# A change to a kernel

A Trainium2 kernel in Tile for eight cores. Each change is traced through the code before it is run; then its result is given, and at the end why.

## The inputs

From the reference program:

~~~python
kernel_name = 'mk_flamingo_gated_d1_seqx_r8_662c69'
~~~

The reference program's inputs, by name, type and shape, before any split over the cores:

~~~text
x: bfloat16 [16, 128, 256]
ctx_2048: bfloat16 [16, 128, 256]
g_xattn: bfloat16 [1]
g_ffn: bfloat16 [1]
L0_xattn_Wq: bfloat16 [256, 256]
L0_xattn_bq: bfloat16 [256]
L0_xattn_Wkv: bfloat16 [256, 512]
L0_xattn_bkv: bfloat16 [512]
L0_xattn_Wp: bfloat16 [256, 256]
L0_xattn_bp: bfloat16 [256]
L0_ffn_router_w: bfloat16 [32, 256]
L0_ffn_expert_bias: bfloat16 [32]
L0_ffn_gate_w: bfloat16 [32, 128, 256]
L0_ffn_up_w: bfloat16 [32, 128, 256]
L0_ffn_down_w: bfloat16 [32, 256, 128]
L0_ffn_shared_gate_w: bfloat16 [128, 256]
L0_ffn_shared_up_w: bfloat16 [128, 256]
L0_ffn_shared_down_w: bfloat16 [256, 128]
~~~

## The kernel

This version passes the check below.

~~~python
import math
import concourse.bass as bass
from concourse import mybir
from concourse.masks import make_identity
F32 = mybir.dt.float32
F16 = mybir.dt.float16
BF = mybir.dt.bfloat16
AF = mybir.ActivationFunctionType
ALU = mybir.AluOpType
AX = mybir.AxisListType
ALLC = ("core_a", "core_b", "hbm")
MAGIC = 12582912.0
LN255 = math.log(255.0)
LN255_HI = 5.5390625
GROUPS = [list(range(8))]
def input_shard_spec():
    return {
        "x": (ALLC, None, None),
        "ctx_2048": (ALLC, None, None),
        "L0_ffn_gate_w": (ALLC, None, None),
        "L0_ffn_up_w": (ALLC, None, None),
        "L0_ffn_down_w": (ALLC, None, None),
    }
def kernel(tc, ins, outs):
    nc = tc.nc
    V, S, G, T = nc.vector, nc.scalar, nc.gpsimd, nc.tensor
    out = outs[0]
    ins = {k: v[:] for k, v in ins.items()}
    with tc.sbuf_pool(name="cst", bufs=1) as cst, tc.sbuf_pool(name="wk", bufs=1) as wk:
        ms = tc.manual_schedule()
        ms.__enter__()
        pk_cm = tc.sbuf_pool(name="pk", bufs=1)
        pk = pk_cm.__enter__()
        ctx_sb = pk.tile([128, 2, 256], BF, name="ctx_sb")
        x_sb = cst.tile([128, 2, 256], BF, name="x_sb")
        wq = pk.tile([128, 2, 256], BF, name="wq")
        wkv = pk.tile([128, 2, 512], BF, name="wkv")
        wp = cst.tile([128, 4, 256], BF, name="wp")
        brow = cst.tile([1, 1024], BF, name="brow")
        gg = cst.tile([128, 2], BF, name="gg")
        rw = cst.tile([32, 256], BF, name="rw")
        eb = cst.tile([1, 32], BF, name="eb")
        wge = pk.tile([128, 5, 256], BF, name="wge")
        wue = pk.tile([128, 5, 256], BF, name="wue")
        wde = pk.tile([128, 5, 2, 128], BF, name="wde")
        nc.sync.dma_start(out=ctx_sb[:], in_=ins["ctx_2048"].rearrange("t p c -> p t c"))
        nc.scalar.dma_start(out=wkv[:], in_=ins["L0_xattn_Wkv"].rearrange("(k p) n -> p k n", p=128))
        nc.sync.dma_start(out=brow[0:1, 0:512], in_=ins["L0_xattn_bkv"][None, :])
        nc.scalar.dma_start(out=x_sb[:], in_=ins["x"].rearrange("t p c -> p t c"))
        nc.sync.dma_start(out=brow[0:1, 512:768], in_=ins["L0_xattn_bq"][None, :])
        nc.sync.dma_start(out=wq[:], in_=ins["L0_xattn_Wq"].rearrange("(k p) n -> p k n", p=128))
        nc.sync.dma_start(out=gg[:, 0:1], in_=ins["g_xattn"][None, :].to_broadcast([128, 1]))
        nc.sync.dma_start(out=gg[:, 1:2], in_=ins["g_ffn"][None, :].to_broadcast([128, 1]))
        nc.sync.dma_start(out=wge[:, 0:4, :], in_=ins["L0_ffn_gate_w"].rearrange("e i d -> i e d"))
        nc.sync.dma_start(out=wue[:, 0:4, :], in_=ins["L0_ffn_up_w"].rearrange("e i d -> i e d"))
        for e in range(4):
            nc.sync.dma_start(out=wde[:, e, :, :], in_=ins["L0_ffn_down_w"][e].rearrange("(b p) i -> p b i", p=128))
        nc.sync.dma_start(out=wge[:, 4, :], in_=ins["L0_ffn_shared_gate_w"])
        nc.sync.dma_start(out=wue[:, 4, :], in_=ins["L0_ffn_shared_up_w"])
        nc.sync.dma_start(out=wde[:, 4, :, :], in_=ins["L0_ffn_shared_down_w"].rearrange("(b p) i -> p b i", p=128))
        nc.sync.dma_start(out=rw[:], in_=ins["L0_ffn_router_w"])
        nc.sync.dma_start(out=eb[:], in_=ins["L0_ffn_expert_bias"][None, :])
        nc.sync.dma_start(out=brow[0:1, 768:1024], in_=ins["L0_xattn_bp"][None, :])
        idb = cst.tile([128, 128], BF, name="idb")
        idh = cst.tile([128, 128], F16, name="idh")
        make_identity(nc, idb[:])
        ones_b = cst.tile([128, 128], BF, name="ones_b")
        V.memset(ones_b[:], 1.0)
        ones_r = cst.tile([1, 256], BF, name="ones_r")
        V.memset(ones_r[:], 1.0)
        ones_f = cst.tile([128, 32], F32, name="ones_f")
        V.memset(ones_f[:], 1.0)
        neg1024 = cst.tile([128, 1], F16, name="neg1024")
        V.memset(neg1024[:], -1024.0)
        eps5 = cst.tile([128, 1], F32, name="eps5")
        V.memset(eps5[:], 1e-5)
        kstA = pk.tile([128, 2, 16, 32], F16, name="kstA")
        kstB = pk.tile([128, 2, 16, 32], F16, name="kstB")
        qst1 = pk.tile([128, 2, 16, 32], F16, name="qst1")
        qstA = pk.tile([128, 2, 16, 32], F16, name="qstA")
        qstB = cst.tile([128, 2, 16, 32], F16, name="qstB")
        wvp = pk.tile([128, 2, 16, 32], BF, name="wvp")
        bvp = pk.tile([1, 16, 32], BF, name="bvp")
        V.memset(kstB[:], 0.0)
        V.memset(kstB[:, :, :, 16:20], 1.0)
        G.memset(bvp[:], 0.0)
        G.memset(wvp[:], 0.0)
        V.memset(wp[:], 0.0)
        for j in range(4):
            nc.sync.dma_start(
                out=wp[32 * j : 32 * j + 16, :, :],
                in_=ins["L0_xattn_Wp"].rearrange("(g j d) n -> j d g n", g=4, j=4)[j],
            )
        ctxT = pk.tile([128, 2, 256], BF, name="ctxT")
        xT = pk.tile([128, 2, 256], BF, name="xT")
        vT = pk.tile([128, 4, 256], F32, name="vT")
        vd = pk.tile([128, 4, 256], F16, name="vd")
        vmine = cst.tile([128, 512], F16, name="vmine")
        vall = cst.tile([128, 8 * 512 + 16], F16, name="vall")
        vm1 = cst.tile([128, 4], F32, name="vm1")
        vm8 = cst.tile([128, 8, 4], F32, name="vm8")
        kmine = [cst.tile([128, 512], F16, name=f"kmine{g}") for g in range(4)]
        kall = [cst.tile([128, 8, 512], F16, name=f"kall{g}") for g in range(4)]
        qT1 = cst.tile([128, 4, 256], F16, name="qT1")
        qTA = cst.tile([128, 4, 256], F16, name="qTA")
        wmine = cst.tile([128, 4 * 768], BF, name="wmine")
        wsh = cst.tile([128, 768], BF, name="wsh")
        wall = cst.tile([128, 8, 4 * 768], BF, name="wall")
        rwT = cst.tile([128, 2, 32], BF, name="rwT")
        wsum = pk.tile([128, 512], F32, name="wsum")
        atH = cst.tile([128, 4, 256], F16, name="atH")
        atL = cst.tile([128, 4, 256], F16, name="atL")
        lsv = cst.tile([128, 4], F32, name="lsv")
        scq = cst.tile([128, 32], F32, name="scq")
        V.memset(vall[:, 4096:4112], 0.0)
        stats = wk.tile([128, 2, 6], F32, name="stats")
        mv = wk.tile([128, 2, 2], F32, name="mv")
        lnv = wk.tile([128, 2], F32, name="lnv")
        rstd = wk.tile([128, 2], F32, name="rstd")
        nmean = wk.tile([128, 2], F32, name="nmean")
        nmr = wk.tile([128, 2], F32, name="nmr")
        cvl = wk.tile([128, 4], F32, name="cvl")
        cv8 = wk.tile([128, 8, 4], F32, name="cv8")
        nmagic = wk.tile([128, 1], F32, name="nmagic")
        tg = cst.tile([128, 2], F32, name="tg")
        vmx = wk.tile([128, 4], F32, name="vmx")
        vrs = wk.tile([128, 4], F32, name="vrs")
        magic = wk.tile([128, 1], F32, name="magic")
        y_sb = [cst.tile([128, 256], BF, name=f"y_sb{t}") for t in range(2)]
        y_all = [cst.tile([128, 8, 256], BF, name=f"y_all{t}") for t in range(2)]
        x2 = [cst.tile([128, 256], F32, name=f"x2_{t}") for t in range(2)]
        hT = [cst.tile([128, 2, 128], F16, name=f"hT{t}") for t in range(2)]
        ebb = cst.tile([128, 32], F32, name="ebb")
        mhalf = cst.tile([128, 1], F32, name="mhalf")
        pbc = [cst.tile([128, 32, 128], F16, name=f"pbc{t}") for t in range(2)]
        pdr = [tc.dram_tile([32, 128], F16, name=f"pdr{t}") for t in range(2)]
        coll = tc.collective(
            replica_groups=GROUPS,
            shared_outs=[vm8[:], cv8[:], vall[:, 0:4096], wall[:]] + [k_[:] for k_ in kall] + [y_[:] for y_ in y_all],
            sems=10,
        )
        cc = coll.__enter__()
        def th(t):
            return t.rearrange("p t h d -> p (t h) d")
        def bc16(sc):
            return sc.unsqueeze(2).to_broadcast([128, 32, 16])
        pa_cm = tc.psum_pool(name="pa", bufs=1)
        pa = pa_cm.__enter__()
        def bank(shape, dtype):
            return pa.tile(shape, dtype, name="st", bufs=4)
        def s1_bank(shape, dtype):
            return pa.tile(shape, dtype, name="s1", bufs=3)
        S.preload_act_table_set("natural_log_exp_and_others")
        pt = bank([128, 2, 256], BF)
        for k in range(2):
            for t in range(2):
                T.transpose(pt[:, k, t * 128 : t * 128 + 128], ctx_sb[:, t, k * 128 : k * 128 + 128], idb[:])
        V.tensor_copy(ctxT[:], pt[:])
        psk = bank([128, 2, 256], F32)
        for t in range(2):
            for k in range(2):
                T.matmul(psk[:, t, :], ctxT[:, k, t * 128 : t * 128 + 128], wkv[:, k, 0:256], start=(k == 0), stop=False)
            T.matmul(psk[:, t, :], ones_r[0:1, 0:128], brow[0:1, 0:256], start=False, stop=True)
        V.tensor_copy(idh[:], idb[:])
        for t in range(2):
            V.bn_stats(stats[:, t, :], x_sb[:, t, :])
            V.bn_aggr(mv[:, t, :], stats[:, t, :])
        V.tensor_scalar(nmean[:], mv[:, :, 0], -1.0, None, op0=ALU.mult)
        S.activation(lnv[:], mv[:, :, 1], AF.Ln, bias=eps5[:], scale=1.0)
        S.activation(rstd[:], lnv[:], AF.Exp, scale=-0.5)
        ptx = bank([128, 2, 256], BF)
        for k in range(2):
            for t in range(2):
                T.transpose(ptx[:, k, t * 128 : t * 128 + 128], x_sb[:, t, k * 128 : k * 128 + 128], idb[:])
        S.copy(xT[:], ptx[:])
        psw = bank([128, 512], F32)
        for k in range(2):
            T.matmul(psw[:, 0:256], ones_b[:], wq[:, k, :], start=(k == 0), stop=(k == 1))
        T.matmul(psw[:, 256:512], ones_r[0:1, 0:128], brow[0:1, 512:768], start=True, stop=True)
        S.copy(wsum[:], psw[:])
        qc = pk.tile([128, 2, 256], F32, name="qc")
        G.tensor_tensor(nmr[:], nmean[:], rstd[:], op=ALU.mult)
        for t in range(2):
            G.tensor_scalar(qc[:, t, :], wsum[:, 0:256], nmr[:, t : t + 1], 0.0, op0=ALU.mult, op1=ALU.add)
        G.tensor_tensor(qc[:], qc[:], wsum[:, 256:512].unsqueeze(1).to_broadcast([128, 2, 256]), op=ALU.add)
        psq = bank([128, 2, 256], F32)
        for t in range(2):
            for k in range(2):
                T.matmul(psq[:, t, :], xT[:, k, t * 128 : t * 128 + 128], wq[:, k, :], start=(k == 0), stop=(k == 1))
        def quant_rows(src, tag):
            am = pk.tile([128, 32], F32, name="am" + tag)
            sc = pk.tile([128, 32], F32, name="sc" + tag)
            rs = pk.tile([128, 32], F32, name="rs" + tag)
            t1 = pk.tile([128, 32, 16], F32, name="t1" + tag)
            s3 = src.rearrange("p t (h d) -> p (t h) d", d=16)
            V.tensor_reduce(am[:], s3, op=ALU.max, axis=AX.X, apply_absolute_value=True)
            V.tensor_scalar(sc[:], am[:], 1.0 / 127.0, 1e-8, op0=ALU.mult, op1=ALU.max)
            V.reciprocal(rs[:], sc[:])
            V.tensor_tensor(t1[:], s3, bc16(rs[:]), op=ALU.mult)
            V.tensor_scalar(t1[:], t1[:], MAGIC, MAGIC, op0=ALU.add, op1=ALU.subtract)
            return t1, sc
        t1k, sck = quant_rows(psk[:], "k")
        kd = pk.tile([128, 32, 16], F32, name="kd")
        V.tensor_tensor(kd[:], t1k[:], bc16(sck[:]), op=ALU.mult)
        S.copy(th(kstA[:])[:, :, 0:16], kd[:])
        G.tensor_copy(th(kstB[:])[:, :, 0:16], kd[:])
        qf = pk.tile([128, 2, 256], F32, name="qf")
        for t in range(2):
            V.scalar_tensor_tensor(qf[:, t, :], psq[:, t, :], rstd[:, t : t + 1], qc[:, t, :], op0=ALU.mult, op1=ALU.add)
        V.tensor_tensor(th(kstA[:])[:, :, 16:32], kd[:], th(kstA[:])[:, :, 0:16], op=ALU.subtract)
        G.tensor_copy(wvp[:, :, :, 0:16], wkv[:, :, 256:512].rearrange("p k (h d) -> p k h d", d=16))
        G.tensor_copy(bvp[0:1, :, 0:16], brow[0:1, 256:512].rearrange("p (h d) -> p h d", d=16))
        G.memset(qstB[:], 0.0)
        G.memset(qstB[:, :, :, 18], LN255_HI)
        G.memset(qstB[:, :, :, 19], LN255 - LN255_HI)
        G.memset(magic[:], MAGIC)
        G.memset(nmagic[:], -MAGIC)
        def k_piece(g):
            ptk = s1_bank([128, 512], F16)
            for i, st in enumerate((kstA, kstB)):
                for t in range(2):
                    T.transpose(
                        ptk[:, i * 256 + t * 128 : i * 256 + t * 128 + 128],
                        st[:, t, 4 * g : 4 * g + 4, :].rearrange("p h d -> p (h d)"),
                        idh[:],
                    )
            S.copy(kmine[g][:], ptk[:])
            cc.remote_dma_broadcast_einops(kall[g][:], kmine[g][:], remote_sem=cc.sems[1 + g], repeat="R p f -> S p R f")
        k_piece(0)
        psv = [bank([128, 2, 256], F32) for _ in range(2)]
        for g in range(4):
            wv = [wvp[:, k, 4 * g : 4 * g + 4, :].rearrange("p h d -> p (h d)") for k in range(2)]
            for k in range(2):
                T.matmul(psv[g // 2][:, g % 2, :], wv[k], ctxT[:, k, :], start=(k == 0), stop=False)
            T.matmul(
                psv[g // 2][:, g % 2, :],
                bvp[0:1, 4 * g : 4 * g + 4, :].rearrange("p h d -> p (h d)"),
                ones_r[0:1, :],
                start=False,
                stop=True,
            )
        t1q, sq_ = quant_rows(qf[:], "q")
        S.copy(th(qst1[:])[:, :, 0:16], t1q[:])
        V.tensor_copy(th(qst1[:])[:, :, 16:32], t1q[:])
        V.tensor_scalar(scq[:], sq_[:], 0.25, None, op0=ALU.mult)
        for j in range(2):
            V.tensor_reduce(vm1[:, 2 * j : 2 * j + 2], psv[j][:], op=ALU.max, axis=AX.X, apply_absolute_value=True)
        cc.remote_dma_broadcast_einops(vm8[:], vm1[:], remote_sem=cc.sems[0], repeat="R p f -> S p R f")
        qd = pk.tile([128, 32, 16], F32, name="qd")
        for g in range(1, 4):
            k_piece(g)
        def q_transposes(st, dst):
            ptq = bank([128, 4, 256], F16)
            for g in range(4):
                for t in range(2):
                    T.transpose(
                        ptq[:, g, t * 128 : t * 128 + 128],
                        st[:, t, 4 * g : 4 * g + 4, :].rearrange("p h d -> p (h d)"),
                        idh[:],
                    )
                if g == 0:
                    S.copy(dst[:, 0, :], ptq[:, 0, :])
            S.copy(dst[:, 1:4, :], ptq[:, 1:4, :])
        q_transposes(qst1, qT1)
        for j in range(2):
            S.copy(vT[:, 2 * j : 2 * j + 2, :], psv[j][:])
        def q_rest1():
            G.tensor_tensor(qd[:], t1q[:], bc16(scq[:]), op=ALU.mult)
            for h_ in range(2):
                S.copy(th(qstA[:])[:, :, 16 * h_ : 16 * h_ + 16], qd[:])
            G.tensor_tensor(th(qstB[:])[:, :, 0:16], qd[:], th(qstA[:])[:, :, 0:16], op=ALU.subtract)
        def q_rest2():
            q_transposes(qstA, qTA)
        def v_scale():
            cc.wait_inc(cc.sems[0], 16, acquire=[vm8[:]])
            V.tensor_reduce(vmx[:], vm8[:].rearrange("p r c -> p c r"), op=ALU.max, axis=AX.X)
            V.tensor_scalar(vmx[:], vmx[:], 1.0 / 127.0, 1e-8, op0=ALU.mult, op1=ALU.max)
            V.reciprocal(vrs[:], vmx[:])
            for g in range(4):
                G.tensor_scalar(vT[:, g, :], vT[:, g, :], vrs[:, g : g + 1], MAGIC, op0=ALU.mult, op1=ALU.add)
            for g in range(4):
                S.activation(vd[:, g, :], vT[:, g, :], AF.Identity, bias=nmagic[:], accum_out=cvl[:, g : g + 1])
            S.activation(lsv[:], vmx[:], AF.Ln)
        def v_send():
            ptv = bank([128, 2, 4, 4, 32], F16)
            for t in range(2):
                for g in range(4):
                    T.transpose(ptv[:, t, g].rearrange("p h d -> p (h d)"), vd[:, g, t * 128 : t * 128 + 128], idh[:])
            S.copy(
                vmine[:].rearrange("p (a d) -> p a d", d=16), ptv[:].rearrange("p t g h d -> p (t g h) d")[:, :, 0:16]
            )
            cc.remote_dma_broadcast_einops(
                vall[:, 0:4096].rearrange("p (r f) -> p r f", r=8), vmine[:], remote_sem=cc.sems[5], repeat="R p f -> S p R f"
            )
            cc.remote_dma_broadcast_einops(cv8[:], cvl[:], remote_sem=cc.sems[9], repeat="R p f -> S p R f")
        def w_prep(e):
            pw = bank([128, 768], BF)
            for b in range(2):
                T.transpose(pw[:, b * 128 : b * 128 + 128], wge[:, e, b * 128 : b * 128 + 128], idb[:])
                T.transpose(pw[:, 256 + b * 128 : 384 + b * 128], wue[:, e, b * 128 : b * 128 + 128], idb[:])
                T.transpose(pw[:, 512 + b * 128 : 640 + b * 128], wde[:, e, b, :], idb[:])
            dst = wmine[:, e * 768 : e * 768 + 768] if e < 4 else wsh[:]
            S.copy(dst, pw[:])
        def w_send():
            cc.remote_dma_broadcast_einops(wall[:], wmine[:], remote_sem=cc.sems[6], repeat="R p f -> S p R f")
            prw = bank([128, 2, 32], BF)
            for k in range(2):
                T.transpose(prw[:, k, :], rw[:, k * 128 : k * 128 + 128], idb[0:32, 0:32])
            S.copy(rwT[:], prw[:])
        def gates1():
            G.tensor_scalar(tg[:], gg[:], -2.0, 80.0, op0=ALU.mult, op1=ALU.min)
            S.activation(tg[:], tg[:], AF.Exp)
            G.tensor_scalar(tg[:], tg[:], 1.0, 1.0, op0=ALU.mult, op1=ALU.add)
        def gates2():
            V.reciprocal(tg[:], tg[:])
            G.tensor_scalar(tg[:], tg[:], 2.0, -1.0, op0=ALU.mult, op1=ALU.add)
        cv = wk.tile([128, 4], F32, name="cv")
        qms, reds, accs, ers = {}, {}, {}, {}
        blocks = [(t, g) for t in range(2) for g in range(4)]
        units = [(t, g, qu, hl) for t, g in blocks for qu in range(4) for hl in range(4)]
        def s1_mm(u):
            t, g, qu, hl = units[u]
            rows = slice(32 * hl, 32 * hl + 32)
            ps = s1_bank([128, 512], F32)
            T.matmul(
                ps[:],
                qT1[rows, g, t * 128 : t * 128 + 128],
                kall[g][rows, 2 * qu : 2 * qu + 2, 0:256],
                start=True,
                stop=True,
                tile_position=(32 * hl, 0),
            )
            return ps
        def s1_red(u, ps):
            t, g, qu, hl = units[u]
            if u % 16 == 0:
                reds[t, g] = wk.tile([128, 4, 4], F32, name="red", bufs=2)
            V.tensor_reduce(reds[t, g][:, hl, qu : qu + 1], ps[:], op=ALU.max, axis=AX.X)
            if u % 16 == 15:
                nm = wk.tile([128, 4], F32, name="nm", bufs=2)
                V.tensor_reduce(nm[:], reds[t, g][:], op=ALU.max, axis=AX.X, negate=True)
                hs = slice(4 * g, 4 * g + 4)
                G.tensor_tensor(nm[:], nm[:], scq[:, t * 16 + 4 * g : t * 16 + 4 * g + 4], op=ALU.mult)
                G.tensor_copy(qstB[:, t, hs, 16], nm[:])
                G.tensor_tensor(qstB[:, t, hs, 17], nm[:], qstB[:, t, hs, 16], op=ALU.subtract)
                pend.append((t, g))
        pend = []
        def qm_flush():
            while pend:
                t, g = pend.pop(0)
                qms[t, g] = wk.tile([128, 128], F16, name="qm", bufs=3)
                ptm = bank([128, 128], F16)
                T.transpose(ptm[:], qstB[:, t, 4 * g : 4 * g + 4, :].rearrange("p h d -> p (h d)"), idh[:])
                S.copy(qms[t, g][:], ptm[:])
        def cv_fin():
            cc.wait_inc(cc.sems[9], 16, acquire=[cv8[:]])
            V.tensor_reduce(cv[:], cv8[:].rearrange("p r c -> p c r"), op=ALU.add, axis=AX.X)
            V.tensor_scalar(cv[:], cv[:], -1024.0, None, op0=ALU.mult)
        later, act_q = [], []
        acc = pa.tile([128, 256], F32, name="acc")
        def pv(t, g, q4, part):
            e, r = ers[t, g, q4]
            for kk in (2 * part, 2 * part + 1):
                kt = q4 * 4 + kk
                for hl in range(4):
                    v0 = kt * 256 + 16 * (4 * g + hl)
                    T.matmul(
                        acc[32 * hl : 32 * hl + 32, 0:128],
                        vall[:, v0 : v0 + 32],
                        r[:, hl, kk * 128 : kk * 128 + 128],
                        start=(kt == 0),
                        stop=(kt == 15),
                        tile_position=(0, 32 * hl),
                        skip_group_check=True,
                    )
            for kk in (2 * part, 2 * part + 1):
                kt = q4 * 4 + kk
                for hl in range(4):
                    T.matmul(
                        acc[32 * hl : 32 * hl + 32, 128:256],
                        ones_f[:],
                        e[:, hl, kk * 128 : kk * 128 + 128],
                        start=False,
                        stop=(kt == 15),
                        tile_position=(0, 32 * hl),
                        skip_group_check=True,
                    )
            if q4 == 3 and part == 1:
                ls = ab.tile([128, 128], F32, name="ls", bufs=2)
                rc = ab.tile([128, 128], F32, name="rc", bufs=2)
                ov = ab.tile([128, 128], F32, name="ov", bufs=2)
                tq = slice(t * 128, t * 128 + 128)
                asb = ab.tile([128, 256], F32, name="asb", bufs=2)
                S.copy(asb[:], acc[:])
                act_q.append(lambda: S.activation(ls[:], asb[:, 128:256], AF.Ln))
                act_q.append(lambda: S.activation(ov[:], asb[:, 0:128], AF.Identity, bias=cv[:, g : g + 1]))
                def last():
                    S.activation(rc[:], ls[:], AF.Exp, scale=-1.0, bias=lsv[:, g : g + 1])
                    later.append(lambda: G.tensor_tensor(ov[:], ov[:], rc[:], op=ALU.mult))
                    later.append(lambda: G.tensor_copy(atH[:, g, tq], ov[:]))
                    later.append(lambda: G.tensor_tensor(atL[:, g, tq], ov[:], atH[:, g, tq], op=ALU.subtract))
                act_q.append(last)
        def mid_hops(t, mbank):
            P = {}
            if t == 0:
                G.memset(mhalf[:], -0.5)
            tq = slice(t * 128, t * 128 + 128)
            def wtile(shape, dtype, name):
                P[name] = wk.tile(shape, dtype, name=name + str(t))
                return P[name]
            def h0():
                pso = mbank([128, 256], F32)
                P["pso"] = pso
                for g in range(4):
                    T.matmul(pso[:], atH[:, g, tq], wp[:, g, :], start=(g == 0), stop=False)
                    T.matmul(pso[:], atL[:, g, tq], wp[:, g, :], start=False, stop=False)
                T.matmul(pso[:], ones_r[0:1, 0:128], brow[0:1, 768:1024], start=False, stop=True)
                if t == 0:
                    pbe = mbank([128, 32], F32)
                    T.matmul(pbe[:], ones_r[0:1, 0:128], eb[:], start=True, stop=True)
                    V.tensor_copy(ebb[:], pbe[:])
            def h1():
                st2 = wtile([128, 6], F32, "st2")
                mv2 = wtile([128, 2], F32, "mv2")
                rs2 = wtile([128, 1], F32, "rs2")
                hf = wtile([128, 256], F32, "hf")
                hh = wtile([128, 256], F16, "hh")
                hl_ = wtile([128, 256], F16, "hl_")
                V.scalar_tensor_tensor(x2[t][:], P["pso"][:], tg[:, 0:1], x_sb[:, t, :], op0=ALU.mult, op1=ALU.add)
                V.bn_stats(st2[:], x2[t][:])
                V.bn_aggr(mv2[:], st2[:])
                V.tensor_scalar(rs2[:], mv2[:, 1:2], 1e-5, None, op0=ALU.add)
                G.tensor_tensor(rs2[:], rs2[:], mhalf[:], op=ALU.pow)
            def h1b():
                rs2, mv2, hf, hh, hl_ = (P[n_] for n_ in ("rs2", "mv2", "hf", "hh", "hl_"))
                V.tensor_scalar(hf[:], x2[t][:], mv2[:, 0:1], rs2[:], op0=ALU.subtract, op1=ALU.mult)
                V.tensor_copy(hh[:], hf[:])
                V.tensor_tensor(hl_[:], hf[:], hh[:], op=ALU.subtract)
            def h2():
                ph = mbank([128, 2, 2, 128], F16)
                hTl = wtile([128, 2, 128], F16, "hTl")
                for j, src in enumerate((P["hh"], P["hl_"])):
                    for k in range(2):
                        T.transpose(ph[:, j, k, :], src[:, k * 128 : k * 128 + 128], idh[:])
                S.copy(hT[t][:], ph[:, 0])
                S.copy(hTl[:], ph[:, 1])
            def h3():
                psl = mbank([128, 32], F32)
                P["psl"] = psl
                for j, src in enumerate((hT[t], P["hTl"])):
                    for k in range(2):
                        T.matmul(psl[:], src[:, k, :], rwT[:, k, :], start=(j == 0 and k == 0), stop=(j == 1 and k == 1))
            def h4():
                ab_ = wtile([128, 32], F32, "ab_")
                ey = wtile([128, 32], F32, "ey")
                S.activation(ab_[:], P["psl"][:], AF.Abs)
                S.activation(ey[:], ab_[:], AF.Exp, scale=-1.0)
            def h5():
                w1 = wtile([128, 32], F32, "w1")
                w2 = wtile([128, 32], F32, "w2")
                sp = wtile([128, 32], F32, "sp")
                V.tensor_scalar(w1[:], P["ey"][:], 1.0, None, op0=ALU.add)
                V.scalar_tensor_tensor(w2[:], w1[:], 1.0, P["ey"][:], op0=ALU.subtract, op1=ALU.subtract)
                V.scalar_tensor_tensor(w2[:], P["psl"][:], 0.0, w2[:], op0=ALU.max, op1=ALU.subtract)
                S.activation(sp[:], w1[:], AF.Ln)
            def h6():
                sp, w2 = P["sp"], P["w2"]
                sco = wtile([128, 32], F32, "sco")
                V.tensor_tensor(sp[:], sp[:], w2[:], op=ALU.add)
                V.tensor_scalar(sp[:], sp[:], 1e-37, None, op0=ALU.max)
                S.activation(sp[:], sp[:], AF.Ln)
                S.activation(sco[:], sp[:], AF.Exp, scale=0.5)
                if t == 1:
                    S.preload_act_table_set("silu_and_others")
            def h6b():
                sco = P["sco"]
                sel_s = wtile([128, 32], F32, "sel_s")
                top = wtile([128, 8], F32, "top")
                pr = wtile([128, 32], F32, "pr")
                ssum = wtile([128, 1], F32, "ssum")
                srec = wtile([128, 1], F32, "srec")
                prh = wtile([128, 32], F16, "prh")
                V.tensor_tensor(sel_s[:], sco[:], ebb[:], op=ALU.add)
                V.max(top[:], sel_s[:])
                V.scalar_tensor_tensor(pr[:], sel_s[:], top[:, 3:4], sco[:], op0=ALU.is_ge, op1=ALU.mult, accum_out=ssum[:])
                V.tensor_scalar(ssum[:], ssum[:], 1e-20, None, op0=ALU.add)
                V.reciprocal(srec[:], ssum[:])
                V.tensor_scalar(prh[:], pr[:], srec[:], None, op0=ALU.mult)
            def h7():
                ppt = mbank([32, 128], F16)
                pT = wtile([32, 128], F16, "pT")
                T.transpose(ppt[:], P["prh"][:], idh[:])
                V.tensor_copy(pT[:], ppt[:])
                nc.sync.dma_start(out=pdr[t][:, :], in_=pT[:])
                nc.sync.dma_start(
                    out=pbc[t][:].rearrange("p e k -> p (e k)"),
                    in_=pdr[t][:, :].rearrange("e k -> (e k)")[None, :].to_broadcast([128, 32 * 128]),
                )
            return [h0, h1, h1b, h2, h3, h4, h5, h6, h6b, h7]
        cc.wait_inc(cc.sems[1], 16, acquire=[kall[0][:]])
        LEAD = 20
        extra = {0: q_rest1, 4: v_scale, 9: q_rest2, 12: v_send, 14: gates1, 18: w_send}
        wp_at = {2: 0, 6: 1, 8: 2, 10: 3, 16: 4}
        nxt = [s1_mm(0), s1_mm(1)]
        for u in range(LEAD):
            if u == 14:
                cc.wait_inc(cc.sems[2], 16, acquire=[kall[1][:]])
            if u + 2 < LEAD:
                nxt.append(s1_mm(u + 2))
            s1_red(u, nxt.pop(0))
            if u in extra:
                extra[u]()
            if u in wp_at:
                w_prep(wp_at[u])
        cc.wait_inc(cc.sems[5], 16, acquire=[vall[:, 0:4096]])
        pk_cm.__exit__(None, None, None)
        egroups = [list(range(i, i + 4)) for i in range(0, 32, 4)] + [[32]]
        items = [(t, eg) for t in range(2) for eg in egroups]
        NI = len(items)
        cs = {}
        def wsl(e):
            return wsh[:] if e == 32 else wall[:, e // 4, (e % 4) * 768 : (e % 4) * 768 + 768]
        def ffn_mm(k, views):
            t, eg = items[k]
            for j, e in enumerate(eg):
                w = wsl(e)
                for part in range(2):
                    for kk in range(2):
                        T.matmul(
                            views[j][:, part * 128 : part * 128 + 128],
                            w[:, part * 256 + kk * 128 : part * 256 + kk * 128 + 128],
                            hT[t][:, kk, :],
                            start=(kk == 0),
                            stop=(kk == 1),
                        )
        def early_up(k):
            tiles = [bank([128, 2, 256], F32) for _ in range(2)]
            ffn_mm(k, [tiles[j // 2][:, j % 2, :] for j in range(4)])
            c = wk.tile([128, 4, 256], F16, name=f"ce{k}")
            for q_, gu in enumerate(tiles):
                V.tensor_scalar(c[:, 2 * q_ : 2 * q_ + 2], gu[:], 7.0, -7.0, op0=ALU.min, op1=ALU.max)
            cs[k] = (c[:, :, 0:128], c[:, :, 128:256], False)
        with tc.sbuf_pool(name="ab", bufs=1) as ab:
            steps = [(t, g, q4) for t, g in blocks for q4 in range(4)]
            LAG = 2
            uu = LEAD
            qm_flush()
            hops0 = mid_hops(0, s1_bank)
            mid_at = {21: 0, 22: 1, 23: 2, 24: 3, 25: 4, 26: 5, 27: 6, 28: 7, 29: 8, 30: 9}
            for i in range(32 + LAG):
                s1p = []
                def one_unit():
                    u = uu + len(s1p)
                    if u < len(units):
                        s1p.append((u, s1_mm(u)))
                if i in (2, 6):
                    cc.wait_inc(cc.sems[4 if i == 6 else 3], 16, acquire=[kall[3 if i == 6 else 2][:]])
                if i < 32:
                    t, g, q4 = steps[i]
                    e = ab.tile([128, 4, 512], F32, name="e", bufs=3)
                    r = ab.tile([128, 4, 512], F16, name="r", bufs=4)
                    ers[t, g, q4] = (e, r)
                    pst = {hl: bank([128, 512], F32) for hl in (2, 3, 0, 1)}
                    def st_mm(hl, kk, part):
                        rows = slice(32 * hl, 32 * hl + 32)
                        kt = q4 * 4 + kk
                        k0 = part * 256 + (kt % 2) * 128
                        rhs = qTA[rows, g, t * 128 : t * 128 + 128] if part == 0 else qms[t, g][rows, :]
                        T.matmul(
                            pst[hl][:, kk * 128 : kk * 128 + 128],
                            kall[g][rows, kt // 2, k0 : k0 + 128],
                            rhs,
                            start=(part == 0),
                            stop=(part == 1),
                            tile_position=(32 * hl, 0),
                        )
                    a_, b_ = (2, 3), (0, 1)
                    one_unit()
                    for kk in range(4):
                        for part in range(2):
                            for hl in a_:
                                st_mm(hl, kk, part)
                            st_mm(0 if kk >= 2 else 1, kk % 2, part)
                        if kk == 1:
                            one_unit()
                    for hl in a_:
                        S.activation(e[:, hl, :], pst[hl][:], AF.Exp)
                    if i >= LAG:
                        pv(*steps[i - LAG], 0)
                    qm_flush()
                    if act_q:
                        act_q.pop(0)()
                    one_unit()
                    for kk in (2, 3):
                        for part in range(2):
                            for hl in b_:
                                st_mm(hl, kk, part)
                    one_unit()
                    for hl in b_:
                        S.activation(e[:, hl, :], pst[hl][:], AF.Exp)
                    if act_q:
                        act_q.pop(0)()
                    G.tensor_scalar(r[:, 2:4], e[:, 2:4], 1.0, 1024.0, op0=ALU.mult, op1=ALU.add)
                    if later:
                        later.pop(0)()
                    G.tensor_scalar(r[:, 0:2], e[:, 0:2], 1.0, 1024.0, op0=ALU.mult, op1=ALU.add)
                for u, ps in s1p:
                    s1_red(u, ps)
                uu += len(s1p)
                if i == 2:
                    cv_fin()
                    gates2()
                if i == 32:
                    cc.wait_inc(cc.sems[6], 16, acquire=[wall[:]])
                if i >= LAG:
                    if i >= 32:
                        pv(*steps[i - LAG], 0)
                    pv(*steps[i - LAG], 1)
                if i in mid_at:
                    hops0[mid_at[i]]()
                if i == 33:
                    early_up(0)
                    early_up(1)
            while act_q:
                act_q.pop(0)()
            while later:
                later.pop(0)()
        pa_cm.__exit__(None, None, None)
        with tc.psum_pool(name="pf", bufs=1) as pf, tc.sbuf_pool(name="fb", bufs=1) as fb:
            def mbank(shape, dtype):
                return pf.tile(shape, dtype, name="m", bufs=2)
            seven = fb.tile([128, 2], F32, name="seven")
            V.memset(seven[:, 0:1], 7.0)
            V.memset(seven[:, 1:2], 14.0)
            gus = {}
            def up(k):
                gus[k] = pf.tile([128, 4, 256], F32, name="gu", bufs=3)
                ffn_mm(k, [gus[k][:, j, :] for j in range(4)])
            def clip(k):
                n = len(items[k][1])
                c = fb.tile([128, 4, 256], F16, name="c", bufs=5)
                V.tensor_scalar(c[:, 0:n], gus[k][:, 0:n], 7.0, -7.0, op0=ALU.min, op1=ALU.max)
                cs[k] = (c[:, :, 0:128], c[:, :, 128:256], False)
            def clip_u(k):
                n = len(items[k][1])
                cu = fb.tile([128, 4, 128], F16, name="cu", bufs=8)
                V.tensor_scalar(cu[:, 0:n], gus[k][:, 0:n, 128:256], 7.0, -7.0, op0=ALU.min, op1=ALU.max)
                cs[k] = cu
            def clip_g(k):
                n = len(items[k][1])
                cg = fb.tile([128, 4, 128], F32, name="cg", bufs=8)
                S.activation(cg[:, 0:n], gus[k][:, 0:n, 0:128], AF.Relu, bias=seven[:, 0:1])
                S.activation(cg[:, 0:n], cg[:, 0:n], AF.Relu, scale=-1.0, bias=seven[:, 1:2])
                cs[k] = (cg, cs[k], True)
            a1s, as_, ss, ys = {}, {}, {}, {}
            def silu(k):
                n = len(items[k][1])
                cg, cu, flip = cs[k]
                ss[k] = fb.tile([128, 4, 128], F16, name="s", bufs=4)
                if flip:
                    S.activation(ss[k][:, 0:n], cg[:, 0:n], AF.Silu, scale=-1.0, bias=seven[:, 0:1])
                else:
                    S.activation(ss[k][:, 0:n], cg[:, 0:n], AF.Silu)
            def prod(k, eng):
                n = len(items[k][1])
                a1s[k] = fb.tile([128, 4, 128], F16, name="a1", bufs=6)
                eng.tensor_tensor(a1s[k][:, 0:n], ss.pop(k)[:, 0:n], cs.pop(k)[1][:, 0:n], op=ALU.mult)
            def mul(k):
                t, eg = items[k]
                if eg[0] == 32:
                    as_[k] = a1s.pop(k)
                    return
                as_[k] = fb.tile([128, 4, 128], F16, name="a", bufs=3)
                V.tensor_tensor(as_[k][:], a1s.pop(k)[:], pbc[t][:, eg[0] : eg[0] + 4, :], op=ALU.mult)
            def down(k):
                t, eg = items[k]
                for j, e in enumerate(eg):
                    if t not in ys:
                        ys[t] = mbank([128, 256], F32)
                    T.matmul(ys[t][:], as_[k][:, j, :], wsl(e)[:, 512:768], start=(e == 0), stop=(e == 32))
                del as_[k]
                if eg[0] == 32:
                    V.scalar_tensor_tensor(y_sb[t][:], ys[t][:], tg[:, 1:2], x2[t][:], op0=ALU.mult, op1=ALU.add)
                    cc.remote_dma_broadcast_einops(
                        y_all[t][:], y_sb[t][:], remote_sem=cc.sems[7 + t], repeat="R p f -> S p R f"
                    )
                    cc.wait_inc(cc.sems[7 + t], 16, acquire=[y_all[t][:]])
                    nc.sync.dma_start(
                        out=out.rearrange("(r t) p c -> p r t c", t=2)[:, :, t, :],
                        in_=y_all[t][:],
                    )
            H = mid_hops(1, mbank)
            up(2)
            clip_u(2)
            clip_g(2)
            up(3)
            clip_u(3)
            clip_g(3)
            H[0]()
            H[1]()
            up(4)
            clip_u(4)
            clip_g(4)
            H[2]()
            up(5)
            clip_u(5)
            clip_g(5)
            up(6)
            H[3]()
            H[4]()
            H[5]()
            H[6]()
            clip_u(6)
            up(7)
            H[7]()
            clip_u(7)
            H[8]()
            clip_g(6)
            clip_g(7)
            up(8)
            clip_u(8)
            clip_g(8)
            H[9]()
            on_act = {10, 12, 14}
            up_at = [0, 1, 2, 4, 5, 7, 8, 10, 11]
            on_dve = {2, 5, 8, 11, 13, 15, 17}
            for j in range(NI + 5):
                if j < NI:
                    silu(j)
                if 0 <= j - 3 < NI:
                    mul(j - 3)
                if j < NI and j not in on_dve:
                    prod(j, G)
                if 0 <= j - 1 < NI and j - 1 in on_dve:
                    prod(j - 1, V)
                if j in up_at:
                    k = 9 + up_at.index(j)
                    up(k)
                    if k in on_act:
                        clip_u(k)
                        clip_g(k)
                    else:
                        clip(k)
                if 0 <= j - 4 < NI:
                    down(j - 4)
        coll.__exit__(None, None, None)
        ms.__exit__(None, None, None)
~~~

## The check

Each version is built for the chip and then run in the instruction-level simulator with its race detector on. The run must end, and the outputs must be finite and agree with the reference within bounds. A version can fail by a data race, a semaphore race, a deadlock, NaN or inf, wrong values, a read of memory that it has not written, or a refusal by the build. The simulator fills memory that was never written with NaN and refuses most reads of bytes that still belong to an earlier tile. Tile gives a tile its slot at its first write; tiles of one tag take their slots in the order in which the code first writes them, while other ready work may be reordered; a deadlock over slots is found when the kernel is built.

## Change 1, to the kernel above

~~~diff
--- before.py
+++ after.py
@@ -247,8 +247,6 @@
             V.tensor_reduce(vm1[:, 2 * j : 2 * j + 2], psv[j][:], op=ALU.max, axis=AX.X, apply_absolute_value=True)
         cc.remote_dma_broadcast_einops(vm8[:], vm1[:], remote_sem=cc.sems[0], repeat="R p f -> S p R f")
         qd = pk.tile([128, 32, 16], F32, name="qd")
-        for g in range(1, 4):
-            k_piece(g)
         def q_transposes(st, dst):
             ptq = bank([128, 4, 256], F16)
             for g in range(4):
@@ -262,6 +260,8 @@
                     S.copy(dst[:, 0, :], ptq[:, 0, :])
             S.copy(dst[:, 1:4, :], ptq[:, 1:4, :])
         q_transposes(qst1, qT1)
+        for g in range(1, 4):
+            k_piece(g)
         for j in range(2):
             S.copy(vT[:, 2 * j : 2 * j + 2, :], psv[j][:])
         def q_rest1():
@@ -576,13 +576,17 @@
                         )
                     a_, b_ = (2, 3), (0, 1)
                     one_unit()
-                    for kk in range(4):
+                    one_unit()
+                    for kk in (0, 1):
                         for part in range(2):
                             for hl in a_:
                                 st_mm(hl, kk, part)
-                            st_mm(0 if kk >= 2 else 1, kk % 2, part)
-                        if kk == 1:
-                            one_unit()
+                    for kk in (2, 3):
+                        for part in range(2):
+                            for hl in a_:
+                                st_mm(hl, kk, part)
+                            for hl in b_:
+                                st_mm(hl, kk - 2, part)
                     for hl in a_:
                         S.activation(e[:, hl, :], pst[hl][:], AF.Exp)
                     if i >= LAG:
@@ -591,15 +595,13 @@
                     if act_q:
                         act_q.pop(0)()
                     one_unit()
+                    one_unit()
                     for kk in (2, 3):
                         for part in range(2):
                             for hl in b_:
                                 st_mm(hl, kk, part)
-                    one_unit()
                     for hl in b_:
                         S.activation(e[:, hl, :], pst[hl][:], AF.Exp)
-                    if act_q:
-                        act_q.pop(0)()
                     G.tensor_scalar(r[:, 2:4], e[:, 2:4], 1.0, 1024.0, op0=ALU.mult, op1=ALU.add)
                     if later:
                         later.pop(0)()
~~~

### Trace

1. The diff, hunk by hunk.
 - Hunk 1 removes `for g in range(1, 4): k_piece(g)` from before `q_transposes`. It touches PSUM tag "s1", `kmine[1..3]`, `kall[1..3]` and sems[2..4].
 - Hunk 2 puts that loop after `q_transposes(qst1, qT1)`. The tag "st" tile `ptq` now precedes it on TensorE, and its copies precede it on ScalarE.
 - Hunk 3 groups the first two `one_unit()` calls at the head of the step. It rewrites the `st_mm` order over the four `pst` banks (tag "st", 4 slots).
 - Hunk 4 places the other two `one_unit()` calls before the last `st_mm` loop (tag "s1", 3 slots). It also removes the second `if act_q: act_q.pop(0)()` of each step.

2. Hunks 1 and 2: does moving `k_piece` break a ring or a semaphore? The "st" order stays pt, psk, ptx, psw, psq, psv0, psv1, ptq, so ptq is the eighth tile and follows psw, which `S.copy(wsum[:], psw[:])` has released. The "s1" order stays pieces 0, 1, 2, 3; piece 3 reuses piece 0's slot after its `S.copy`. Each send still uses `cc.sems[1 + g]`, and the waits on sems[2], [3] and [4] come later in the code. `kstA` and `kstB` are complete before either position, and `qst1` is written by the `S.copy` and `V.tensor_copy` above. This closes.

3. Hunk 3: is every score block still computed once? The old loop gave hl=1 columns kk=0,1 (during kk 0,1) and hl=0 columns kk=0,1 (during kk 2,3). The new one gives a_=(2,3) kk 0..3, and during kk=2,3 gives both b_ members `st_mm(hl, kk - 2, part)`, so kk 0 and 1. The later loop `for kk in (2, 3)` gives b_ the rest. That is 4 heads × 4 blocks × 2 parts, as before.

4. Do the start flags clear an open sum? `start=(part == 0)`, and each pst tile is [128,512] F32, 2048 bytes, one bank. The Trainium skill's PSUM page says a first matmul clears the bits of the whole bank over the quadrants it writes. Inside one bank the order is kk 0 part 0, kk 0 part 1, kk 1 part 0, and so on; the interleaved matmuls go to other banks. No group is open when the next one starts. Row tiles 32*hl also each have their own bank, which answers the row-tile collision question.

5. Slots of "st": the first-write order was 2, 3, 1, 0 and is now 2, 3, 0, 1. All four are written before `qm_flush`, whose `ptm` is a fifth tile and takes a slot released by the exp of heads 2 and 3. Those exps need only a_ blocks, which TensorE already has. No cycle.

6. Slots of "s1": do four units on three slots deadlock? The fourth unit waits for the reduction of the first. That reduction needs only unit 1 and earlier VectorE work. At i=22 `pso` also holds a slot until `h1`; units 3 and 4 then wait for the reductions of units 1 and 2, which VectorE reaches before `h1`. There are still four calls per step: at i=0 units 20..23, at i=13 units 72..75, at i=26 units 124..127. The `qms` and `kall` schedule is therefore unchanged: block b's last unit falls in i=4b-2, is flushed at 4b-1 and used at 4b.

7. Hunk 4, the removed pop. `pv(..., 1)` with q4 == 3 pushes three entries (`ls`, `ov`, `last`), and `last` pushes three onto `later`: the product, `atH`, `atL`. For block b the push is at the end of step 4b+3+LAG = 4b+5. One pop per step keeps up with three entries per four steps, so there is no backlog. For block 0: push at i=5, `ls` at 6, `ov` at 7, `last` at 8. Then `later` pops one per step: the product at 8 (the pop follows `last` in that step), `atH` at 9, `atL` at 10.

8. Are the bufs=2 tiles still enough? `ov` of block 0 lives from 7 to 10, and the next `ov` is written at 11. `ls` lives from 6 to 8, with the next at 10; `asb` from 5 to 7, with the next at 9. This closes.

9. Who reads atH and atL? `h0` reads `atH[:, g, tq]` and `atL[:, g, tq]` for g=0..3 with t=0. `mid_at` has `21: 0`, so `hops0[0]()` is called at the end of step i=21. Is block 3, (t=0, g=3), finished by then?
 - Old: push at the end of 17; at 18 `ls` and `ov`; at 19 `last`, then the product; at 20 `atH`; at 21 `atL`, popped between the two `G.tensor_scalar` calls, ahead of the hop at the end of that step.
 - New: push at the end of 17; at 18 `ls`; at 19 `ov`; at 20 `last` and the product; at 21 `atH`; at 22 `atL`.
 In the new code the matmul `T.matmul(pso[:], atL[:, g, tq], wp[:, g, :], ...)` with g=3 is written one step ahead of `G.tensor_tensor(atL[:, g, tq], ...)`.

10. Could an earlier block or a memset have filled those bytes? `atL = cst.tile([128, 4, 256], F16, name="atL")` has no memset. Its only writer is the `later` lambda, at `[:, g, t*128 : t*128+128]`. Blocks 0, 1 and 2 write g=0, 1, 2, with block 2's `atL` at i=18. Region g=3, columns 0..127 has no earlier writer. Tile's dependencies follow code order, so the later write is ordered behind the read rather than ahead of it. The order is fixed by the Python trace and does not depend on timing.

11. What the read returns: the tile is in `cst`, opened first with one slot, so no earlier tile owned the bytes. They were never written, and the simulator has NaN there. That NaN would enter `pso`, `x2[0]`, the router and y, if the run goes on past the read. For t=1, the `while act_q` and `while later` drains run before `H[0]()`, so blocks 4..7 are complete there.

12. Weighing: the only fault is the pop cadence. The reordered `st_mm`, the unit placement and the `k_piece` move all close. The read of `atL[:, 3, 0:128]` at i=21 precedes its sole writer on every schedule. The forecast is a read of never-written memory; NaN downstream is the same fault seen later and the nearest alternative class.

Verdict before the run: it reads memory that it has not written, or goes out of bounds (chance of passing: 3 in 100).

### Result

The version read memory that it had not written, or went out of bounds.

~~~text
concourse.bass_interp.WorkerFailure: Worker process crashed during simulation: 1 (exit code 1), 2 (exit code 1), 3 (exit code 1), 4 (exit code 1), 5 (exit code 1), 6 (exit code 1), 7 (exit code 1), 8 (exit code 1)
Worker 1 raised RuntimeError: Attempt to read data for sbuf tensor atL_193 (id: 56) accessed memory that's uninitialized
(The other workers' errors are in this exception's `raised`, and on stderr.)
~~~

## Trying a fix

Step 9 found this fault and step 10 excluded another writer: `atL_193` in the message is `atL`, read by `h0` at i=21, whereas its g=3 write comes at i=22. Shifting every hop one step supplies that write first and keeps the single pop.

~~~diff
--- before.py
+++ after.py
@@ -547,5 +547,5 @@
             qm_flush()
             hops0 = mid_hops(0, s1_bank)
-            mid_at = {21: 0, 22: 1, 23: 2, 24: 3, 25: 4, 26: 5, 27: 6, 28: 7, 29: 8, 30: 9}
+            mid_at = {22: 0, 23: 1, 24: 2, 25: 3, 26: 4, 27: 5, 28: 6, 29: 7, 30: 8, 31: 9}
             for i in range(32 + LAG):
                 s1p = []
~~~

At i=22 `later` writes `atL` for g=3 before `h0` reads it. The last hop falls at i=31, ahead of `early_up` at i=33. `pso` and `psl` hold tag "s1" slots across one and two steps as before, and units end at i=26, so pressure does not grow. Blocks 6 and 7 finish in the drains within two buffers of `ov` and `ls`. The residual risk is a slot cycle from the paired units that the crash hid. Chance of passing: 88 in 100.

The patched version passed the check.

The run confirms that `h0`, called at the end of i=22, finds all it reads written; it does not settle a chip, where the patched version was not run. The crash did not hide a slot cycle, as the try supposed: a deadlock over slots is found when the kernel is built, and change 1 had been built before it crashed in the simulator. The patch cures the fault. It gives up no part of the change, but every hop comes one step later, the last at i=31, two steps before `early_up`. Restoring the removed `act_q` pop is another place, and it would take back that line.

## Why change 1 failed

The deciding rule comes from the code and the message: a dependency tracked in trace order cannot put a later write before a read, and no earlier write fills those bytes. Before the change, two `act_q` pops per step put the last `later` entry ahead of the hop traced at the end of the same step. A chip would be harmed too: the projection would use whatever SBUF held there and give wrong results (not run).

The trace in hindsight. The forecast was right. Steps 9 and 10 decided it, and both hold. The recount gives the same numbers for the eighth "st" tile, the units 20..23, 72..75 and 124..127, and the lifetimes in step 8. Step 6 leaves out `pbe`, the second "s1" tile of `h0`, and rests on how a freed slot is given out; the failing version reached simulation, so the build found no slot deadlock. The patched version keeps the moved `k_piece` loop, the reordered `st_mm`, the grouped units and the single pop, which settles those doubts for the check.

To carry over. When a change removes a pop from a queue of deferred work, recount the step at which each entry runs, through any queue it feeds, against every consumer placed at a fixed step such as `mid_at`.
